# Transformer block: layer norm, causal attention, top-2 gated mixture of experts

A Trainium2 kernel in raw Bass, and a series of changes to it. Each change is traced through the code, then its result is given.

The kernel handles the batches in a software pipeline: one list, STEPS, interleaves the attention of batch b with the expert layers of batch f = b - 1. Each of the four compute engines walks the same list and runs its share of every step, while the sync queue loads x and stores the output. Batch 0 runs only the attention steps, with the weights prepared in between; the last batch ends with the expert steps alone. Matmul results go through two-bank PSUM tensors (`ring`, `st_ps`, `l1_ps`) and the accumulators `acc_ps` and `pv_ps`, and the scalar and vector engines move them into SBUF. Ordering between the engines is by semaphores that only rise, with most targets computed from the batch number and the position of a step in the list.

## The inputs

The reference program's inputs, by name, type and shape:

~~~text
L0_attn_x: float32 [8, 512, 128]
L0_attn_ln_w: float32 [128]
L0_attn_ln_b: float32 [128]
L0_attn_wq: float32 [16, 128, 8]
L0_attn_wk: float32 [16, 128, 8]
L0_attn_wv: float32 [16, 128, 8]
L0_attn_wo: float32 [128, 128]
L0_ffn_W_gate: float32 [128, 8]
L0_ffn_W1: float32 [8, 128, 512]
L0_ffn_b1: float32 [8, 512]
L0_ffn_W2: float32 [8, 512, 128]
L0_ffn_b2: float32 [8, 128]
~~~

## The kernel

This version passes the check below.

~~~python
from contextlib import ExitStack
import concourse.bass as bass
from concourse import mybir
P = 128
F32 = mybir.dt.float32
F32R = mybir.dt.float32r
F16 = mybir.dt.float16
BF16 = mybir.dt.bfloat16
ALU = mybir.AluOpType
ACT = mybir.ActivationFunctionType
X = mybir.AxisListType.X
EPS = 1e-5
MASKED = -1e30
UNITS = 10
def schedule():
    steps, ffn = [], [0]
    def ffn_next(count):
        for _ in range(count):
            k = ffn[0]
            if k == 0:
                steps.append(("XE", 0))
            if k < 32:
                steps.append(("L1", k))
                if k % 4 == 0 and k < 28:
                    steps.append(("XE", k // 4 + 1))
            if 2 <= k < 34:
                steps.append(("L2", k - 2))
            ffn[0] += 1
    def head_tail(h):
        steps.append(("PM", h))
        if h >= 1:
            steps.append(("LO", h - 1))
        if h >= 3:
            steps.append(("PV", h - 3))
            if (h - 3) % 4 == 3:
                steps.append(("ON", (h - 3) // 4))
    def scores(g):
        for u in range(UNITS):
            if g < 4:
                steps.append(("MX", g, u))
            if g >= 1:
                steps.append(("ST", g - 1, u))
                if u % 5 == 4:
                    head_tail(4 * (g - 1) + 2 * (u // 5))
                if u in (1, 6) and 4 * (g - 1) + 2 * (u // 5) - 1 >= 0:
                    head_tail(4 * (g - 1) + 2 * (u // 5) - 1)
            if u % 3 == 2:
                ffn_next(1)
        if g < 4:
            steps.append(("NM", g))
    steps.append(("LN1",))
    steps.append(("ACC0",))
    ffn_next(4)
    steps.append(("YT",))
    ffn_next(2)
    for i in range(4):
        steps.append(("PJ", i))
    ffn_next(2)
    for g in range(4):
        steps.append(("KT", g))
        steps.append(("QT", g))
        if g >= 1:
            steps.append(("QM", g - 1))
        else:
            ffn_next(1)
        scores(g)
    steps.append(("QM", 3))
    scores(4)
    head_tail(15)
    steps.append(("LO", 15))
    ffn_next(2)
    for h in (13, 14, 15):
        steps.append(("PV", h))
    steps.append(("ON", 3))
    ffn_next(1)
    steps.append(("AT",))
    ffn_next(1)
    steps.append(("WO",))
    ffn_next(2)
    steps.append(("X2T",))
    ffn_next(1)
    steps.append(("GT",))
    ffn_next(2)
    steps.append(("MKT",))
    ffn_next(34 - ffn[0])
    steps.append(("OA",))
    steps.append(("OT",))
    return steps
STEPS = schedule()
FFN_STEPS = ("ACC0", "XE", "L1", "L2", "OA", "OT")
RING_STEPS = ("YT", "PJ", "KT", "QT", "MX", "QM", "AT", "WO", "X2T", "GT", "MKT")
RING_AT = {s: n for n, s in enumerate([s for s in STEPS if s[0] in RING_STEPS])}
RING = len(RING_AT)
L1_AT = {s: n for n, s in enumerate([s for s in STEPS if s[0] in ("XE", "L1")])}
L1_USES = len(L1_AT)
assert RING % 2 == 0 and L1_USES % 2 == 0 and sum(s[0] == "L2" for s in STEPS) == 32
def moe_block_kernel(nc, x, ln_w, ln_b, wqkv, wo, w_gate, w1, b1, w2, b2, out):
    B, S, D = x.shape
    E, _, H = w1.shape
    T = S // P
    HEADS, HD = 16, 8
    HG = 4
    R = 32
    C = H // P
    N1 = E * C
    BLK = 10
    SCALE = float(HD) ** -0.5
    VW = 32
    x_t = x.rearrange("b (t p) d -> b p t d", p=P)
    out_t = out.rearrange("b (t p) d -> b p t d", p=P)
    w1_t = w1.rearrange("e d h -> d e h")
    w2_t = w2.rearrange("e (c p) d -> p e c d", p=P)
    with ExitStack() as ctx:
        def sb(name, shape, dt=F32):
            return ctx.enter_context(nc.sbuf_tensor(name, shape, dt))
        def sem(name):
            return ctx.enter_context(nc.semaphore(name))
        ring = ctx.enter_context(nc.psum_tensor("ring", [P, 2, 512], F32))
        st_ps = ctx.enter_context(nc.psum_tensor("st_ps", [P, 2, 512], F32))
        l1_ps = ctx.enter_context(nc.psum_tensor("l1_ps", [P, 2, 512], F32))
        acc_ps = ctx.enter_context(nc.psum_tensor("acc_ps", [P, 512], F32))
        pv_ps = ctx.enter_context(nc.psum_tensor("pv_ps", [P, 512], F32))
        ident = sb("ident", [P, P])
        ident_b = sb("ident_b", [P, P], BF16)
        causal = sb("causal", [P, P], BF16)
        pick = sb("pick", [P, E, P], F32R)
        half_neg = sb("half_neg", [P, T])
        eps = sb("eps", [P, T])
        lnw = sb("lnw", [P, 1])
        lnb = sb("lnb", [P, 1])
        wqkv_s = sb("wqkv_s", [P, 3 * P])
        wo_s = sb("wo_s", [P, D])
        wg_s = sb("wg_s", [P, E])
        b1_s = sb("b1_s", [E, H])
        b2_x = sb("b2_x", [P, D], F32R)
        w1_hi = sb("w1_hi", [P, E, H], F32R)
        w1_lo = sb("w1_lo", [P, E, H], F32R)
        w2_hi = sb("w2_hi", [P, N1, D], F32R)
        w2_lo = sb("w2_lo", [P, N1, D], F32R)
        xb = sb("xb", [P, T, D])
        stats = sb("stats", [P, T, 6])
        mv = sb("mv", [P, T, 2])
        rs = sb("rs", [P, 6, T])
        yn = sb("yn", [P, T, D])
        xn = sb("xn", [P, T, D])
        xr = xn
        y_t = sb("y_t", [P, S])
        qk = sb("qk", [P, T, 2, HEADS, R])
        vr = sb("vr", [P, T, HEADS, HD])
        v_op = sb("v_op", [P, T, HEADS, VW], BF16)
        kz = sb("kz", [P, 2, HG, S], F32R)
        q1 = sb("q1", [P, 2, S], F32R)
        q2 = sb("q2", [P, 2, S], F32R)
        bmax = sb("bmax", [P, HEADS, BLK])
        nmax = sb("nmax", [P, T, HG])
        p32 = sb("p32", [P, 4, BLK * P])
        p_hi = sb("p_hi", [P, 4, BLK * P], F16)
        p_lo = sb("p_lo", [P, 4, BLK * P], F16)
        osum = sb("osum", [P, T * HG, HD])
        rden = sb("rden", [P, T * HG])
        attn = sb("attn", [P, T, HEADS, HD])
        a_t = y_t
        x1 = sb("x1", [P, T, D])
        xn2 = yn
        x2_t = sb("x2_t", [P, S])
        gate = sb("gate", [P, T, E])
        top = sb("top", [P, T, 8])
        gsel = sb("gsel", [P, T, E])
        gexp = sb("gexp", [P, T, E])
        gsum = sb("gsum", [P, T])
        m_tok = sb("m_tok", [P, T, P])
        m_t = sb("m_t", [P, S], F32R)
        xe = sb("xe", [P, 2, S])
        xe_hi = sb("xe_hi", [P, 2, S], F32R)
        xe_lo = sb("xe_lo", [P, 2, S], F32R)
        stage = p32[:, :, 0:H]
        pick_f = p32[:, :, H:H + 2 * P].rearrange("p a (b k) -> p a b k", b=2)
        w1c = xe
        mean_w = attn[:, 0, :, :].rearrange("p h e -> p (h e)")
        b2_f = osum[:, :, :].rearrange("p n e -> p (n e)")
        h_hi = sb("h_hi", [P, 3, S], F32R)
        h_lo = sb("h_lo", [P, 3, S], F32R)
        acc_s = sb("acc_s", [P, S])
        ob = sb("ob", [P, T, D])
        consts_loaded = sem("consts_loaded")
        stage_loaded = [sem(f"stage_loaded{k}") for k in range(4)]
        x_loaded = sem("x_loaded")
        out_stored = sem("out_stored")
        waited_apart = sem("waited_apart")
        tables_set = sem("tables_set")
        consts_built = sem("consts_built")
        b1_scaled = sem("b1_scaled")
        w1_mean = sem("w1_mean")
        w1_centred = sem("w1_centred")
        w_hi_ready = sem("w_hi_ready")
        w_lo_ready = sem("w_lo_ready")
        b2_hi_ready = sem("b2_hi_ready")
        pick_ready = sem("pick_ready")
        stats_ready = sem("stats_ready")
        rs_step = sem("rs_step")
        rstd_ready = sem("rstd_ready")
        xn_ready = sem("xn_ready")
        xr_ready = sem("xr_ready")
        ring_filled = sem("ring_filled")
        y_t_ready = sem("y_t_ready")
        qk_hi_ready = sem("qk_hi_ready")
        qk_lo_ready = sem("qk_lo_ready")
        v1_ready = sem("v1_ready")
        v_rest_ready = sem("v_rest_ready")
        v2_ready = sem("v2_ready")
        v3_ready = sem("v3_ready")
        kz_ready = sem("kz_ready")
        q1_ready = sem("q1_ready")
        q2_ready = sem("q2_ready")
        bmax_ready = sem("bmax_ready")
        nmax_ready = sem("nmax_ready")
        m_cleared = sem("m_cleared")
        m_hi_ready = sem("m_hi_ready")
        m_ready = sem("m_ready")
        st_filled = sem("st_filled")
        exp_ready = sem("exp_ready")
        p_masked = sem("p_masked")
        p_hi_ready = sem("p_hi_ready")
        p_lo_ready = sem("p_lo_ready")
        pv_done = sem("pv_done")
        osum_ready = sem("osum_ready")
        pv_read = sem("pv_read")
        attn_ready = sem("attn_ready")
        a_t_ready = sem("a_t_ready")
        x1_ready = sem("x1_ready")
        xn2_ready = sem("xn2_ready")
        x2_t_ready = sem("x2_t_ready")
        gate_step = sem("gate_step")
        gexp_ready = sem("gexp_ready")
        m_tok_ready = sem("m_tok_ready")
        m_t_ready = sem("m_t_ready")
        xe_ready = sem("xe_ready")
        xe_hi_ready = sem("xe_hi_ready")
        xe_lo_ready = sem("xe_lo_ready")
        acc_begun = sem("acc_begun")
        l1_filled = sem("l1_filled")
        h_hi_ready = sem("h_hi_ready")
        h_lo_ready = sem("h_lo_ready")
        l2_done = sem("l2_done")
        acc_saved = sem("acc_saved")
        ot_filled = sem("ot_filled")
        ob_ready = sem("ob_ready")
        def since(eng, signal, value):
            if not (isinstance(value, int) and value <= 0):
                eng.wait_ge(signal, value)
        def read_by(step, b):
            k, g = step[0], (step[1] if len(step) > 1 else 0)
            return {
                "YT": lambda: (y_t_ready, b + 1),
                "PJ": lambda: (qk_lo_ready, T * b + g + 1),
                "KT": lambda: (kz_ready, HEADS * b + HG * g + HG),
                "QT": lambda: (q1_ready, HG * b + g + 1),
                "QM": lambda: (q2_ready, HG * b + g + 1),
                "MX": lambda: (bmax_ready, 40 * b + UNITS * g + step[2] + 1),
                "AT": lambda: (a_t_ready, b + 1),
                "WO": lambda: (x1_ready, b + 1),
                "X2T": lambda: (x2_t_ready, b + 1),
                "GT": lambda: (gate_step, 8 * b + 1),
                "MKT": lambda: (m_t_ready, b + 1),
                "XE": lambda: (xe_ready, E * b + g + 1),
                "L1": lambda: (h_lo_ready, N1 * b + g + 1),
            }[k]()
        def apart(eng):
            eng.sem_inc(waited_apart, 1)
        def bank_free(eng, at, step, b):
            users = list(at)
            n = at[step] - 2
            if n >= 0:
                eng.wait_ge(*read_by(users[n], b))
            else:
                signal, value = read_by(users[-1], b - 1)
                since(eng, signal, value)
        def ring_full(eng, step, b):
            eng.wait_ge(ring_filled, RING * b + RING_AT[step] + 1)
        def unit(g, u):
            pair, v = u // 5, u % 5
            head = 2 * pair + (1 if v in (2, 3) else 0)
            return pair, v, head
        def run(steps, one, b, f):
            for s in steps:
                one(s, b, f)
        first = [s for s in STEPS if s[0] not in FFN_STEPS]
        last = [s for s in STEPS if s[0] in FFN_STEPS]
        block = ctx.enter_context(nc.Block())
        @block.sync
        def _(sp):
            sp.dma_start(xb[:, :, :], x_t[0]).then_inc(x_loaded, 16)
            for dst, src in ((lnw[:, :], ln_w.rearrange("(d a) -> d a", a=1)), (lnb[:, :], ln_b.rearrange("(d a) -> d a", a=1)),
                             (wqkv_s[:, :], wqkv), (wo_s[:, :], wo), (wg_s[:, :], w_gate),
                             (b1_s[:, :], b1)):
                sp.dma_start(dst, src).then_inc(consts_loaded, 16)
            sp.wait_ge(tables_set, 1)
            for k in range(3):
                sp.dma_start(b2_f[32 * k:32 * k + E, :], b2).then_inc(consts_loaded, 16)
            for n in range(2 * E):
                e = n % E
                if n >= 4:
                    sp.wait_ge(w_lo_ready, n - 3)
                src = w1_t[:, e, :] if n < E else w2_t[:, e, :, :]
                dst = stage[:, n % 4, :] if n < E else stage[:, n % 4, :].rearrange("p (c d) -> p c d", c=C)
                sp.dma_start(dst, src).then_inc(stage_loaded[n % 4], 16)
            def load(b, src):
                sp.wait_ge(xr_ready, b + 1)
                sp.dma_start(xb[:, :, :], src).then_inc(x_loaded, 16)
            def store(f, dst):
                sp.wait_ge(ob_ready, f + 1)
                sp.dma_start(dst, ob[:, :, :]).then_inc(out_stored, 16)
            load(0, x_t[1])
            with sp.Fori(1, B - 1) as b:
                load(b, x_t[bass.ds(b + 1, 1)].rearrange("a p t d -> p (a t) d"))
                store(b - 1, out_t[bass.ds(b - 1, 1)].rearrange("a p t d -> p (a t) d"))
            store(B - 2, out_t[B - 2])
            store(B - 1, out_t[B - 1])
            sp.wait_ge(out_stored, 16 * B)
        @block.gpsimd
        def _(pool):
            g = nc.gpsimd
            g.memset(b2_f[:, :], 0.0).then_inc(tables_set, 1)
            g.memset(ident[:, :], 0.0)
            g.memset(causal[:, :], 0.0)
            g.memset(pick_f, 0.0)
            g.memset(mean_w[:, :], 1.0 / D)
            g.memset(half_neg[:, :], -0.5)
            g.memset(eps[:, :], EPS)
            g.memset(qk[:, :, :, :, :], 0.0)
            g.memset(v_op[:, :, :, 3 * HD:VW], 1.0)
            g.memset(m_tok[:, :, :], 0.0)
            g.memset(kz[:, :, :, :].bitcast(F32), 0.0).then_inc(tables_set, 1)
            pool.wait_ge(tables_set, 2)
            g.affine_select(out=ident[:, :], in_=ident[:, :], compare_op=ALU.not_equal, fill=1.0, base=0,
                            pattern=[[-1, P]], channel_multiplier=1)
            g.affine_select(out=causal[:, :], in_=causal[:, :], compare_op=ALU.is_ge, fill=MASKED, base=0,
                            pattern=[[-1, P]], channel_multiplier=1)
            g.memset(qk[:, :, 1, :, 3 * HD:3 * HD + 2], 1.0)
            g.affine_select(out=pick_f, in_=pick_f, compare_op=ALU.not_equal, fill=1.0, base=0,
                            pattern=[[-2, 4], [-1, 2], [0, P]], channel_multiplier=1).then_inc(tables_set, 1)
            pool.wait_ge(tables_set, 3)
            g.tensor_copy(ident_b[:, :], ident[:, :])
            g.affine_select(out=pick_f, in_=pick_f, compare_op=ALU.not_equal, fill=1.0, base=-32,
                            pattern=[[-2, 4], [-1, 2], [0, P]], channel_multiplier=1).then_inc(consts_built, 1)
            def weights():
                for n in range(2 * E):
                    e = n % E
                    pool.wait_ge(w_hi_ready, n + 1)
                    if n < E:
                        g.tensor_tensor(w1_lo[:, e, :], w1c[:, n % 2, :], w1_hi[:, e, :].bitcast(F32), ALU.subtract).then_inc(w_lo_ready, 1)
                    else:
                        g.tensor_tensor(w2_lo[:, C * e:C * e + C, :], stage[:, n % 4, :].rearrange("p (c d) -> p c d", c=C),
                                        w2_hi[:, C * e:C * e + C, :].bitcast(F32), ALU.subtract).then_inc(w_lo_ready, 1)
            def power(dst, src, n):
                pool.wait_ge(rs_step, n)
                return g.tensor_tensor(dst, src, half_neg[:, :], ALU.pow)
            def one(s, b, f):
                k = s[0]
                if k == "LN1":
                    pool.wait_ge(stats_ready, 4 * b + 2)
                    z = 8 * b
                    g.tensor_tensor(rs[:, 0, :], mv[:, :, 1], eps[:, :], ALU.add).then_inc(rs_step, 1)
                    power(rs[:, 1, :], rs[:, 0, :], z + 1).then_inc(rs_step, 1)
                    pool.wait_ge(rs_step, z + 2)
                    g.tensor_tensor(rs[:, 2, :], rs[:, 1, :], mv[:, :, 1], ALU.mult).then_inc(rs_step, 1)
                    pool.wait_ge(rs_step, z + 3)
                    g.tensor_tensor(rs[:, 3, :], rs[:, 2, :], rs[:, 1, :], ALU.mult).then_inc(rs_step, 1)
                    pool.wait_ge(rs_step, z + 4)
                    g.tensor_tensor(rs[:, 4, :], rs[:, 3, :], eps[:, :], ALU.add).then_inc(rs_step, 1)
                    power(rs[:, 5, :], rs[:, 4, :], z + 5).then_inc(rs_step, 1)
                    pool.wait_ge(rs_step, z + 6)
                    g.tensor_tensor(rs[:, 0, :], rs[:, 5, :], rs[:, 1, :], ALU.mult).then_inc(rstd_ready, 1)
                    pool.wait_ge(xn_ready, b + 1)
                    g.tensor_tensor(xr[:, :, :], xb[:, :, :], xn[:, :, :], ALU.add).then_inc(xr_ready, 1)
                    since(pool, q2_ready, HG * b)
                    apart(pool)
                    g.memset(qk[:, :, 0, :, 3 * HD:3 * HD + 2], 0.0).then_inc(m_cleared, 1)
                elif k == "PJ":
                    if s[1] == T - 1:
                        pool.wait_ge(v2_ready, b + 1)
                        g.tensor_tensor(v_op[:, :, :, 2 * HD:3 * HD], vr[:, :, :, :], v_op[:, :, :, HD:2 * HD],
                                        ALU.subtract).then_inc(v3_ready, 1)
                elif k == "PM":
                    h = s[1]
                    pool.wait_ge(exp_ready, 40 * b + 10 * (h // 4) + 5 * (h % 4 // 2) + 5)
                    apart(pool)
                    v = p32[:, h % 4, 0:T * P].rearrange("p (t s) -> p t s", t=T)
                    g.affine_select(out=v, in_=v, compare_op=ALU.is_ge, fill=0.0, base=0,
                                    pattern=[[0, T], [1, P]], channel_multiplier=-1).then_inc(p_masked, 1)
                elif k == "LO":
                    h = s[1]
                    pool.wait_ge(p_hi_ready, HEADS * b + h + 1)
                    since(pool, pv_done, HEADS * b + h - 3)
                    g.tensor_tensor(p_lo[:, h % 4, :], p32[:, h % 4, :], p_hi[:, h % 4, :], ALU.subtract).then_inc(p_lo_ready, 1)
                elif k == "X2T":
                    pool.wait_ge(stats_ready, 4 * b + 4)
                    g.tensor_tensor(rs[:, 0, :], mv[:, :, 1], eps[:, :], ALU.add).then_inc(rs_step, 1)
                    pool.wait_ge(rs_step, 8 * b + 7)
                    g.tensor_tensor(rs[:, 1, :], rs[:, 0, :], half_neg[:, :], ALU.pow).then_inc(rs_step, 1)
                elif k == "XE":
                    e = s[1]
                    pool.wait_ge(xe_hi_ready, E * f + e + 1)
                    g.tensor_tensor(xe_lo[:, e % 2, :], xe[:, e % 2, :], xe_hi[:, e % 2, :].bitcast(F32), ALU.subtract).then_inc(xe_lo_ready, 1)
            run(first[:6], one, 0, None)
            weights()
            run(first[6:], one, 0, None)
            run(STEPS, one, 1, 0)
            with pool.Fori(2, B) as b:
                run(STEPS, one, b, b - 1)
            run(last, one, None, B - 1)
        @block.scalar
        def _(act):
            a = nc.scalar
            copy = ACT.Copy
            def weights():
                act.wait_ge(consts_built, 1)
                a.activation(pick[:, :, :].rearrange("p (a b) k -> p a b k", b=2), pick_f, copy).then_inc(pick_ready, 1)
                act.wait_ge(consts_loaded, 16 * 9)
                a.activation(b1_s[:, :], b1_s[:, :], copy, scale=-1.0 / D).then_inc(b1_scaled, 1)
                a.activation(b2_x[:, :], b2_f[:, :], copy).then_inc(b2_hi_ready, 1)
                for n in range(2 * E):
                    e = n % E
                    if n < E:
                        act.wait_ge(w1_centred, n + 1)
                        a.activation(w1_hi[:, e, :], w1c[:, n % 2, :], copy).then_inc(w_hi_ready, 1)
                    else:
                        act.wait_ge(stage_loaded[n % 4], 16 * (n // 4 + 1))
                        a.activation(w2_hi[:, C * e:C * e + C, :], stage[:, n % 4, :].rearrange("p (c d) -> p c d", c=C),
                                     copy).then_inc(w_hi_ready, 1)
            def one(s, b, f):
                k = s[0]
                bank = RING_AT.get(s, 0) % 2
                if k == "YT":
                    ring_full(act, s, b)
                    if isinstance(b, int):
                        act.wait_ge(consts_loaded, 16 * 9)
                    a.activation(y_t[:, :], ring[:, bank, :], ACT.Identity, bias=lnb[:, 0:1], scale=lnw[:, 0:1]).then_inc(y_t_ready, 1)
                elif k == "PJ":
                    i = s[1]
                    ring_full(act, s, b)
                    since(act, pv_done, HEADS * b)
                    a.activation(v_op[:, i, :, 0:HD], ring[:, bank, 2 * P:3 * P].rearrange("p (h e) -> p h e", e=HD), copy).then_inc(v1_ready, 1)
                    v = qk[:, i, :, :, 0:HD].rearrange("p k h e -> p (k h) e")
                    a.activation(v.bitcast(F32R), ring[:, bank, 0:2 * P].rearrange("p (h e) -> p h e", e=HD),
                                 copy).then_inc(qk_hi_ready, 1)
                elif k == "KT":
                    g = s[1]
                    ring_full(act, s, b)
                    for hh in range(HG):
                        rows = slice(R * hh, R * hh + R)
                        a.activation(kz[rows, g % 2, hh, :], ring[rows, bank, :], copy).then_inc(kz_ready, 1)
                elif k == "QT":
                    g = s[1]
                    ring_full(act, s, b)
                    a.activation(q1[:, g % 2, :], ring[:, bank, :], copy).then_inc(q1_ready, 1)
                elif k == "QM":
                    g = s[1]
                    ring_full(act, s, b)
                    a.activation(q2[:, g % 2, :], ring[:, bank, :], copy).then_inc(q2_ready, 1)
                elif k == "ST":
                    g, u = s[1], s[2]
                    pair, v, head = unit(g, u)
                    act.wait_ge(st_filled, 40 * b + 10 * g + u + 1)
                    if isinstance(b, int):
                        act.wait_ge(w_lo_ready, 2 * E)
                    since(act, p_lo_ready, HEADS * b + 4 * g + 2 * pair - 2)
                    slot = (4 * g + head) % 4
                    if v in (0, 2):
                        dst, src = p32[:, slot, 0:512], st_ps[:, (10 * g + u) % 2, :]
                    elif v in (1, 3):
                        dst, src = p32[:, slot, 512:1024], st_ps[:, (10 * g + u) % 2, :]
                    else:
                        dst = p32[:, 2 * pair:2 * pair + 2, 1024:1280]
                        src = st_ps[:, (10 * g + u) % 2, :].rearrange("p (h s) -> p h s", h=2)
                    a.activation(dst, src, ACT.Exp, scale=SCALE).then_inc(exp_ready, 1)
                elif k == "AT":
                    ring_full(act, s, b)
                    a.activation(a_t[:, :], ring[:, bank, :], copy).then_inc(a_t_ready, 1)
                elif k == "X2T":
                    ring_full(act, s, b)
                    since(act, xe_ready, E * b)
                    a.activation(x2_t[:, :], ring[:, bank, :], copy).then_inc(x2_t_ready, 1)
                elif k == "GT":
                    act.wait_ge(gate_step, 8 * b + 3)
                    a.activation(gexp[:, :, :], gate[:, :, :], ACT.Exp).then_inc(gexp_ready, 1)
                elif k == "MKT":
                    ring_full(act, s, b)
                    since(act, xe_ready, E * b)
                    a.activation(m_t[:, :], ring[:, bank, :], copy).then_inc(m_t_ready, 1)
                elif k == "XE":
                    e = s[1]
                    act.wait_ge(xe_ready, E * f + e + 1)
                    a.activation(xe_hi[:, e % 2, :], xe[:, e % 2, :], copy).then_inc(xe_hi_ready, 1)
                elif k == "L1":
                    n = s[1]
                    act.wait_ge(l1_filled, L1_USES * f + L1_AT[s] + 1)
                    since(act, l2_done, N1 * f + max(n - 2, 0))
                    a.activation(h_hi[:, n % 3, :], l1_ps[:, L1_AT[s] % 2, :], ACT.Relu).then_inc(h_hi_ready, 1)
                elif k == "OA":
                    act.wait_ge(l2_done, N1 * f + N1)
                    since(act, ot_filled, f)
                    a.activation(acc_s[:, :], acc_ps[:, :], copy).then_inc(acc_saved, 1)
            run(first[:6], one, 0, None)
            weights()
            run(first[6:], one, 0, None)
            run(STEPS, one, 1, 0)
            with act.Fori(2, B) as b:
                run(STEPS, one, b, b - 1)
            run(last, one, None, B - 1)
        @block.vector
        def _(dve):
            v = nc.vector
            def norm_stats(src, z):
                for i in range(T):
                    last = v.bn_stats(stats[:, i, :], src[:, i, :])
                last.then_inc(stats_ready, 1)
                dve.wait_ge(stats_ready, z + 1)
                apart(dve)
                for i in range(T):
                    last = v.bn_aggr(mv[:, i, :], stats[:, i, :])
                last.then_inc(stats_ready, 1)
            def weights():
                dve.wait_ge(b2_hi_ready, 1)
                v.tensor_tensor(b2_x[64:64 + R, :], b2_f[64:64 + R, :], b2_x[64:64 + R, :].bitcast(F32), ALU.subtract).then_inc(b2_hi_ready, 1)
                for e in range(E):
                    dve.wait_ge(w1_mean, e + 1)
                    if e >= 2:
                        dve.wait_ge(w_lo_ready, e - 1)
                    v.tensor_tensor(w1c[:, e % 2, :], stage[:, e % 4, :], l1_ps[:, e % 2, :], ALU.subtract).then_inc(w1_centred, 1)
            def one(s, b, f):
                k = s[0]
                bank = RING_AT.get(s, 0) % 2
                if k == "LN1":
                    dve.wait_ge(x_loaded, 16 * b + 16)
                    since(dve, xn2_ready, b)
                    norm_stats(xb, 4 * b)
                    dve.wait_ge(rstd_ready, b + 1)
                    for i in range(T):
                        v.tensor_scalar(yn[:, i, :], xb[:, i, :], mv[:, i, 0:1], rs[:, 0, i:i + 1], ALU.subtract, ALU.mult)
                    since(dve, x1_ready, b)
                    for i in range(T):
                        last = v.tensor_scalar(xn[:, i, :], xb[:, i, :], mv[:, i, 0:1], rs[:, 1, i:i + 1], ALU.subtract, ALU.mult)
                    last.then_inc(xn_ready, 1)
                elif k == "PJ":
                    i = s[1]
                    dve.wait_ge(qk_hi_ready, T * b + i + 1)
                    v.tensor_tensor(vr[:, i, :, :], ring[:, bank, 2 * P:3 * P].rearrange("p (h e) -> p h e", e=HD),
                                    v_op[:, i, :, 0:HD], ALU.subtract).then_inc(v_rest_ready, 1)
                    v.tensor_copy(qk[:, i, 1, :, HD:2 * HD], qk[:, i, 1, :, 0:HD])
                    v.tensor_copy(qk[:, i, 0, :, 2 * HD:3 * HD], qk[:, i, 0, :, 0:HD])
                    v.tensor_tensor(qk[:, i, 0, :, HD:2 * HD], ring[:, bank, 0:P].rearrange("p (h e) -> p h e", e=HD),
                                    qk[:, i, 0, :, 0:HD], ALU.subtract)
                    v.tensor_tensor(qk[:, i, 1, :, 2 * HD:3 * HD], ring[:, bank, P:2 * P].rearrange("p (h e) -> p h e", e=HD),
                                    qk[:, i, 1, :, 0:HD], ALU.subtract).then_inc(qk_lo_ready, 1)
                    if i == T - 1:
                        dve.wait_ge(v_rest_ready, T * b + T)
                        v.tensor_copy(v_op[:, :, :, HD:2 * HD], vr[:, :, :, :]).then_inc(v2_ready, 1)
                elif k == "MX":
                    g, u = s[1], s[2]
                    pair, w, head = unit(g, u)
                    h = HG * g + head
                    ring_full(dve, s, b)
                    blocks = ring[:, bank, :].rearrange("p (k s) -> p k s", k=4)
                    if w in (0, 2):
                        dst = bmax[:, h, 0:4]
                    elif w in (1, 3):
                        dst = bmax[:, h, 4:8]
                    else:
                        dst = bmax[:, HG * g + 2 * pair:HG * g + 2 * pair + 2, 8:10]
                        blocks = ring[:, bank, :].rearrange("p (h k s) -> p h k s", h=2, k=2)
                    v.tensor_reduce(dst, blocks, X, ALU.max).then_inc(bmax_ready, 1)
                elif k == "NM":
                    g = s[1]
                    dve.wait_ge(bmax_ready, 40 * b + UNITS * g + UNITS)
                    dve.wait_ge(m_cleared, b + 1)
                    hs = slice(HG * g, HG * g + HG)
                    for i, (lo, hi) in enumerate(((7, 8), (8, 10), (4, 7), (0, 4))):
                        last = v.tensor_reduce(nmax[:, i, :], bmax[:, hs, lo:hi], X, ALU.max, negate=True)
                    last.then_inc(nmax_ready, 1)
                    dve.wait_ge(nmax_ready, HG * b + g + 1)
                    v.tensor_copy(qk[:, :, 0, hs, 3 * HD].bitcast(F32R), nmax[:, :, :]).then_inc(m_hi_ready, 1)
                    dve.wait_ge(m_hi_ready, HG * b + g + 1)
                    v.tensor_tensor(qk[:, :, 0, hs, 3 * HD + 1], nmax[:, :, :], qk[:, :, 0, hs, 3 * HD],
                                    ALU.subtract).then_inc(m_ready, 1)
                elif k == "PM":
                    h = s[1]
                    dve.wait_ge(p_masked, HEADS * b + h + 1)
                    since(dve, pv_done, HEADS * b + h - 3)
                    v.tensor_copy(p_hi[:, h % 4, :], p32[:, h % 4, :]).then_inc(p_hi_ready, 1)
                elif k == "ON":
                    g = s[1]
                    dve.wait_ge(pv_done, HEADS * b + HG * g + HG)
                    o = pv_ps[:, :].rearrange("p (n c) -> p n c", c=VW)
                    v.tensor_reduce(osum[:, :, :], o[:, :, 0:3 * HD].rearrange("p n (k e) -> p n e k", k=3), X, ALU.add)
                    v.reciprocal(rden[:, :], o[:, :, 3 * HD]).then_inc(pv_read, 1)
                    dve.wait_ge(pv_read, HG * b + g + 1)
                    for i in range(T):
                        r = rden[:, HG * i:HG * i + HG].rearrange("p (h a) -> p h a", a=1).broadcast_to([P, HG, HD])
                        last = v.tensor_tensor(attn[:, i, HG * g:HG * g + HG, :], osum[:, HG * i:HG * i + HG, :], r, ALU.mult)
                    last.then_inc(attn_ready, 1)
                    dve.wait_ge(attn_ready, HG * b + g + 1)
                elif k == "WO":
                    ring_full(dve, s, b)
                    dve.wait_ge(xr_ready, b + 1)
                    since(dve, acc_begun, b)
                    v.tensor_tensor(x1[:, :, :], ring[:, bank, :].rearrange("p (t d) -> p t d", t=T), xr[:, :, :],
                                    ALU.add).then_inc(x1_ready, 1)
                    dve.wait_ge(x1_ready, b + 1)
                    norm_stats(x1, 4 * b + 2)
                    dve.wait_ge(rs_step, 8 * b + 8)
                    for i in range(T):
                        last = v.tensor_scalar(xn2[:, i, :], x1[:, i, :], mv[:, i, 0:1], rs[:, 1, i:i + 1], ALU.subtract, ALU.mult)
                    last.then_inc(xn2_ready, 1)
                elif k == "GT":
                    z = 8 * b
                    ring_full(dve, s, b)
                    v.tensor_copy(gate[:, :, :], ring[:, bank, 0:T * E].rearrange("p (t e) -> p t e", t=T)).then_inc(gate_step, 1)
                    dve.wait_ge(gate_step, z + 1)
                    apart(dve)
                    for i in range(T):
                        last = v.max(top[:, i, :], gate[:, i, :])
                    last.then_inc(gate_step, 1)
                    dve.wait_ge(gate_step, z + 2)
                    v.tensor_tensor(gsel[:, :, :], gate[:, :, :], top[:, :, 1:2].broadcast_to([P, T, E]), ALU.is_ge)
                    v.tensor_tensor(gate[:, :, :], gate[:, :, :], top[:, :, 0:1].broadcast_to([P, T, E]), ALU.subtract).then_inc(gate_step, 1)
                    dve.wait_ge(gexp_ready, b + 1)
                    v.tensor_tensor(gsel[:, :, :], gexp[:, :, :], gsel[:, :, :], ALU.mult).then_inc(gate_step, 1)
                    dve.wait_ge(gate_step, z + 4)
                    v.tensor_reduce(gsum[:, :], gsel[:, :, :], X, ALU.add).then_inc(gate_step, 1)
                    dve.wait_ge(gate_step, z + 5)
                    v.reciprocal(gsum[:, :], gsum[:, :]).then_inc(gate_step, 1)
                    dve.wait_ge(gate_step, z + 6)
                    v.tensor_tensor(gate[:, :, :], gsel[:, :, :], gsum[:, :].rearrange("p (t a) -> p t a", a=1).broadcast_to([P, T, E]),
                                    ALU.mult).then_inc(gate_step, 1)
                    dve.wait_ge(gate_step, z + 7)
                    v.tensor_scalar(m_tok[:, :, 0:E].bitcast(F32R), gate[:, :, :], 1.0 / E, None, ALU.mult)
                    v.tensor_scalar(m_tok[:, :, 64:64 + E].bitcast(F32R), gate[:, :, :], 1.0 / E, None, ALU.mult).then_inc(gate_step, 1)
                    dve.wait_ge(gate_step, z + 8)
                    v.scalar_tensor_tensor(out=m_tok[:, :, 32:32 + E], in0=gate[:, :, :], scalar=1.0 / E, in1=m_tok[:, :, 0:E],
                                           op0=ALU.mult, op1=ALU.subtract).then_inc(m_tok_ready, 1)
                elif k == "XE":
                    e = s[1]
                    dve.wait_ge(l1_filled, L1_USES * f + L1_AT[s] + 1)
                    dve.wait_ge(x2_t_ready, f + 1)
                    since(dve, xe_lo_ready, E * f + max(e - 1, 0))
                    v.scalar_tensor_tensor(out=xe[:, e % 2, :], in0=x2_t[:, :], scalar=1.0, in1=l1_ps[:, L1_AT[s] % 2, :],
                                           op0=ALU.add, op1=ALU.mult).then_inc(xe_ready, 1)
                elif k == "L1":
                    n = s[1]
                    dve.wait_ge(h_hi_ready, N1 * f + n + 1)
                    since(dve, l2_done, N1 * f + max(n - 2, 0))
                    v.scalar_tensor_tensor(out=h_lo[:, n % 3, :], in0=l1_ps[:, L1_AT[s] % 2, :], scalar=0.0,
                                           in1=h_hi[:, n % 3, :].bitcast(F32), op0=ALU.max, op1=ALU.subtract).then_inc(h_lo_ready, 1)
                elif k == "OT":
                    dve.wait_ge(ot_filled, f + 1)
                    since(dve, out_stored, 16 * f)
                    v.tensor_copy(ob[:, :, :], pv_ps[:, :].rearrange("p (t d) -> p t d", t=T)).then_inc(ob_ready, 1)
            run(first[:6], one, 0, None)
            weights()
            run(first[6:], one, 0, None)
            run(STEPS, one, 1, 0)
            with dve.Fori(2, B) as b:
                run(STEPS, one, b, b - 1)
            run(last, one, None, B - 1)
        @block.tensor
        def _(pe):
            t = nc.tensor
            def weights():
                pe.wait_ge(b1_scaled, 1)
                for e in range(E):
                    pe.wait_ge(stage_loaded[e % 4], 16 * (e // 4 + 1))
                    if e >= 2:
                        pe.wait_ge(w1_centred, e - 1)
                    t.matmul(l1_ps[:, e % 2, :], mean_w[:, :], stage[:, e % 4, :], start=True, stop=False)
                    t.matmul(l1_ps[:, e % 2, :], pick_f[0:E, e // 2, e % 2, :], b1_s[:, :], start=False, stop=True).then_inc(w1_mean, 1)
            def turn(bank, src):
                for i in range(T):
                    last = t.transpose(bank[:, i * P:(i + 1) * P], src(i), ident[:, :])
                return last
            def one(s, b, f):
                k = s[0]
                if s in RING_AT:
                    bank_free(pe, RING_AT, s, b)
                    bank = ring[:, RING_AT[s] % 2, :]
                elif s in L1_AT:
                    bank_free(pe, L1_AT, s, f)
                    bank = l1_ps[:, L1_AT[s] % 2, :]
                if k == "YT":
                    if isinstance(b, int):
                        pe.wait_ge(consts_built, 1)
                        pe.wait_ge(consts_loaded, 16 * 9)
                    pe.wait_ge(xn_ready, b + 1)
                    turn(bank, lambda i: yn[:, i, :]).then_inc(ring_filled, 1)
                elif k == "PJ":
                    i = s[1]
                    pe.wait_ge(y_t_ready, b + 1)
                    t.matmul(bank[:, 0:3 * P], y_t[:, i * P:(i + 1) * P], wqkv_s[:, :], start=True, stop=True).then_inc(ring_filled, 1)
                elif k in ("KT", "QT"):
                    g = s[1]
                    pe.wait_ge(qk_lo_ready, T * b + T)
                    pe.wait_ge(m_cleared, b + 1)
                    which = 1 if k == "KT" else 0
                    turn(bank, lambda i: qk[:, i, which, HG * g:HG * g + HG, :].rearrange("p h r -> p (h r)")).then_inc(ring_filled, 1)
                elif k == "QM":
                    g = s[1]
                    pe.wait_ge(m_ready, HG * b + g + 1)
                    turn(bank, lambda i: qk[:, i, 0, HG * g:HG * g + HG, :].rearrange("p h r -> p (h r)")).then_inc(ring_filled, 1)
                elif k == "MX":
                    g, u = s[1], s[2]
                    pair, v, head = unit(g, u)
                    pe.wait_ge(kz_ready, HEADS * b + HG * g + HG)
                    pe.wait_ge(q1_ready, HG * b + g + 1)
                    def rows(i, head, at):
                        n = (i + 1) * P
                        t.matmul(bank[:, at:at + n], q1[:, g % 2, i * P:(i + 1) * P], kz[:, g % 2, head, 0:n], start=True, stop=False)
                        return t.matmul(bank[:, at + n - P:at + n], ident_b[:, :], causal[:, :], start=False, stop=True)
                    if v in (0, 2):
                        last = rows(3, head, 0)
                    elif v in (1, 3):
                        rows(2, head, 0)
                        last = rows(0, head, 3 * P)
                    else:
                        rows(1, 2 * pair, 0)
                        last = rows(1, 2 * pair + 1, 2 * P)
                    last.then_inc(ring_filled, 1)
                elif k == "ST":
                    g, u = s[1], s[2]
                    pair, v, head = unit(g, u)
                    n = 10 * g + u
                    since(pe, exp_ready, 40 * b + n - 1)
                    pe.wait_ge(q2_ready, HG * b + g + 1)
                    st = st_ps[:, n % 2, :]
                    def cols(j, head, lo, hi, at):
                        return t.matmul(st[:, at:at + (hi - lo) * P], kz[:, g % 2, head, j * P:(j + 1) * P],
                                        q2[:, g % 2, lo * P:hi * P], start=True, stop=True)
                    if v in (0, 2):
                        for j in range(T):
                            last = cols(j, head, j, j + 1, j * P)
                    elif v in (1, 3):
                        cols(0, head, 1, 4, 0)
                        last = cols(2, head, 3, 4, 3 * P)
                    else:
                        cols(1, 2 * pair, 2, 4, 0)
                        last = cols(1, 2 * pair + 1, 2, 4, 2 * P)
                    last.then_inc(st_filled, 1)
                elif k == "PV":
                    h = s[1]
                    pe.wait_ge(p_lo_ready, HEADS * b + h + 1)
                    if h == 0:
                        pe.wait_ge(v3_ready, b + 1)
                        since(pe, ob_ready, b - 1)
                    if h % HG == 0:
                        since(pe, pv_read, HG * b + h // HG)
                    at = {(j, j): j for j in range(T)}
                    at.update({(0, 1): 4, (0, 2): 5, (0, 3): 6, (2, 3): 7, (1, 2): 8, (1, 3): 9})
                    for i in range(T):
                        o = pv_ps[:, (HG * i + h % HG) * VW:(HG * i + h % HG) * VW + 3 * HD + 1]
                        for j in range(i + 1):
                            c = at[(j, i)] * P
                            rhs = v_op[:, j, h, 0:3 * HD + 1]
                            t.matmul(o, p_hi[:, h % 4, c:c + P], rhs, start=(j == 0), stop=False)
                            last = t.matmul(o, p_lo[:, h % 4, c:c + P], rhs, start=False, stop=(j == i))
                    last.then_inc(pv_done, 1)
                elif k == "AT":
                    pe.wait_ge(attn_ready, HG * b + HG)
                    turn(bank, lambda i: attn[:, i, :, :].rearrange("p h e -> p (h e)")).then_inc(ring_filled, 1)
                elif k == "WO":
                    pe.wait_ge(a_t_ready, b + 1)
                    for i in range(T):
                        last = t.matmul(bank[:, i * P:(i + 1) * P], a_t[:, i * P:(i + 1) * P], wo_s[:, :], start=True, stop=True)
                    last.then_inc(ring_filled, 1)
                elif k == "X2T":
                    pe.wait_ge(xn2_ready, b + 1)
                    turn(bank, lambda i: xn2[:, i, :]).then_inc(ring_filled, 1)
                elif k == "GT":
                    pe.wait_ge(x2_t_ready, b + 1)
                    for i in range(T):
                        last = t.matmul(bank[:, i * E:(i + 1) * E], x2_t[:, i * P:(i + 1) * P], wg_s[:, :], start=True, stop=True)
                    last.then_inc(ring_filled, 1)
                elif k == "MKT":
                    pe.wait_ge(m_tok_ready, b + 1)
                    turn(bank, lambda i: m_tok[:, i, :]).then_inc(ring_filled, 1)
                elif k == "XE":
                    e = s[1]
                    pe.wait_ge(m_t_ready, f + 1)
                    pe.wait_ge(pick_ready, 1)
                    t.matmul(bank[:, :], pick[:, e, :], m_t[:, :], start=True, stop=True).then_inc(l1_filled, 1)
                elif k == "ACC0":
                    since(pe, acc_saved, f)
                    pe.wait_ge(m_t_ready, f + 1)
                    pe.wait_ge(x1_ready, f + 1)
                    pe.wait_ge(b2_hi_ready, 2)
                    t.matmul(acc_ps[:, :], b2_x[:, :], m_t[:, :], start=True, stop=False)
                    for i in range(T):
                        last = t.matmul(acc_ps[:, i * P:(i + 1) * P], x1[:, i, :], ident[:, :], start=False, stop=False)
                    last.then_inc(acc_begun, 1)
                elif k == "L1":
                    n = s[1]
                    e, c = n // C, n % C
                    if c == 0:
                        pe.wait_ge(xe_lo_ready, E * f + e + 1)
                        pe.wait_ge(w_lo_ready, 2 * E)
                    w = slice(c * P, c * P + P)
                    t.matmul(bank, w1_lo[:, e, w], xe_hi[:, e % 2, :], start=True, stop=False)
                    t.matmul(bank, w1_hi[:, e, w], xe_lo[:, e % 2, :], start=False, stop=False)
                    t.matmul(bank, w1_hi[:, e, w], xe_hi[:, e % 2, :], start=False, stop=True).then_inc(l1_filled, 1)
                elif k == "L2":
                    n = s[1]
                    pe.wait_ge(h_lo_ready, N1 * f + n + 1)
                    t.matmul(acc_ps[:, :], w2_lo[:, n, :], h_hi[:, n % 3, :], start=False, stop=False)
                    t.matmul(acc_ps[:, :], w2_hi[:, n, :], h_lo[:, n % 3, :], start=False, stop=False)
                    t.matmul(acc_ps[:, :], w2_hi[:, n, :], h_hi[:, n % 3, :], start=False, stop=(n == N1 - 1)).then_inc(l2_done, 1)
                elif k == "OT":
                    pe.wait_ge(acc_saved, f + 1)
                    pe.wait_ge(pv_read, HG * B if b is None else HG * b + HG)
                    since(pe, ob_ready, f)
                    turn(pv_ps, lambda i: acc_s[:, i * P:(i + 1) * P]).then_inc(ot_filled, 1)
            run(first[:6], one, 0, None)
            weights()
            run(first[6:], one, 0, None)
            run(STEPS, one, 1, 0)
            with pe.Fori(2, B) as b:
                run(STEPS, one, b, b - 1)
            run(last, one, None, B - 1)
_INS = ["x", "ln_w", "ln_b", "wqkv", "wo", "w_gate", "w1", "b1", "w2", "b2"]
def kernel(L0_attn_x, L0_attn_ln_w, L0_attn_ln_b, L0_attn_wq, L0_attn_wk, L0_attn_wv, L0_attn_wo,
           L0_ffn_W_gate, L0_ffn_W1, L0_ffn_b1, L0_ffn_W2, L0_ffn_b2):
    import numpy as _np
    import concourse.bacc as _bacc
    from concourse import mybir as _mybir
    from concourse.bass_utils import run_bass_kernel_spmd as _run
    def by_input(w):
        return _np.transpose(_np.asarray(w), (1, 0, 2)).reshape(w.shape[1], -1)
    wqkv = _np.concatenate([by_input(w) for w in (L0_attn_wq, L0_attn_wk, L0_attn_wv)], axis=1)
    given = [L0_attn_x, L0_attn_ln_w, L0_attn_ln_b, wqkv, L0_attn_wo, L0_ffn_W_gate, L0_ffn_W1, L0_ffn_b1, L0_ffn_W2, L0_ffn_b2]
    nc = _bacc.Bacc("TRN2", target_bir_lowering=False, num_devices=1)
    arrays, args = {}, []
    for name, a in zip(_INS, given):
        a = _np.ascontiguousarray(a)
        arrays[f"in_{name}_dram"] = a
        args.append(nc.dram_tensor(f"in_{name}_dram", a.shape, _mybir.dt.from_np(a.dtype), kind="ExternalInput").ap())
    out = nc.dram_tensor("out_dram", arrays["in_x_dram"].shape, _mybir.dt.float32, kind="ExternalOutput").ap()
    moe_block_kernel(nc, *args, out)
    r = _run(nc, [arrays], core_ids=[0])
    return r.results[0]["out_dram"]
~~~

## The check

Each version is built for the chip and then run in the instruction-level simulator with its race detector on. The run must end, and the outputs must be finite and agree with the reference within bounds. A version can fail by a data race (a PSUM bank conflict among them), a semaphore race, a deadlock, NaN or inf, wrong values, a read of memory that it has not written, or a refusal by the build. The simulator fills memory that was never written with NaN and refuses most reads of bytes that still belong to an earlier tile.

## Change 1, to the kernel above

~~~diff
--- before.py
+++ after.py
@@ -405,8 +405,7 @@
             run(first[:6], one, 0, None)
             weights()
             run(first[6:], one, 0, None)
-            run(STEPS, one, 1, 0)
-            with pool.Fori(2, B) as b:
+            with pool.Fori(1, B) as b:
                 run(STEPS, one, b, b - 1)
             run(last, one, None, B - 1)
         @block.scalar
@@ -504,8 +503,7 @@
             run(first[:6], one, 0, None)
             weights()
             run(first[6:], one, 0, None)
-            run(STEPS, one, 1, 0)
-            with act.Fori(2, B) as b:
+            with act.Fori(1, B) as b:
                 run(STEPS, one, b, b - 1)
             run(last, one, None, B - 1)
         @block.vector
@@ -659,8 +657,7 @@
             run(first[:6], one, 0, None)
             weights()
             run(first[6:], one, 0, None)
-            run(STEPS, one, 1, 0)
-            with dve.Fori(2, B) as b:
+            with dve.Fori(1, B) as b:
                 run(STEPS, one, b, b - 1)
             run(last, one, None, B - 1)
         @block.tensor
@@ -819,8 +816,7 @@
             run(first[:6], one, 0, None)
             weights()
             run(first[6:], one, 0, None)
-            run(STEPS, one, 1, 0)
-            with pe.Fori(2, B) as b:
+            with pe.Fori(1, B) as b:
                 run(STEPS, one, b, b - 1)
             run(last, one, None, B - 1)
 _INS = ["x", "ln_w", "ln_b", "wqkv", "wo", "w_gate", "w1", "b1", "w2", "b2"]
~~~

The change drops the unrolled pass run(STEPS, one, 1, 0) on the four compute engines and starts their Fori loops at 1. Two things are to be checked: whether every value that since and bank_free now compute from a register is a valid, correct wait at b = 1 and f = 0, and whether the waits under isinstance(b, int) are needed only in the batch 0 pass.

A register value given to `since` always becomes a wait. At b = 1, `HEADS * b + h - 3` is at least 13, `HEADS * b + 4 * g + 2 * pair - 2` at least 14 and `40 * b + n - 1` at least 39, the same numbers an integer b gives. The lowest values in f, and `b - 1` for ob_ready, are 0; `max(n - 2, 0)` and `max(e - 1, 0)` keep them from going lower, and a wait for 0 is met at once. In `bank_free` the first two ring steps wait for MKT's m_t_ready at 1, which batch 0 supplies. The first two users of L1_AT wait for `N1 * b + g + 1` with -1 and 31, so 32 * -1 + 32 = 0, right for the first expert pass.

The guarded waits are consts_built and consts_loaded in YT and w_lo_ready at `2 * E` in the scalar engine's ST. Each engine passes its own in batch 0, where b is the integer 0, before entering its loop. The semaphores only rise and the constants and weights are prepared no later than batch 0, so batch 1 inherits the order.

Verdict: it passes the check.

Result: the version passed the check.

## Change 2, on top of change 1

~~~diff
--- before.py
+++ after.py
@@ -604,7 +604,6 @@
                     since(dve, acc_begun, b)
                     v.tensor_tensor(x1[:, :, :], ring[:, bank, :].rearrange("p (t d) -> p t d", t=T), xr[:, :, :],
                                     ALU.add).then_inc(x1_ready, 1)
-                    dve.wait_ge(x1_ready, b + 1)
                     norm_stats(x1, 4 * b + 2)
                     dve.wait_ge(rs_step, 8 * b + 8)
                     for i in range(T):
@@ -816,7 +815,8 @@
             run(first[:6], one, 0, None)
             weights()
             run(first[6:], one, 0, None)
-            with pe.Fori(1, B) as b:
+            run(STEPS, one, 1, 0)
+            with pe.Fori(2, B) as b:
                 run(STEPS, one, b, b - 1)
             run(last, one, None, B - 1)
 _INS = ["x", "ln_w", "ln_b", "wqkv", "wo", "w_gate", "w1", "b1", "w2", "b2"]
~~~

The change removes the vector engine's wait on x1_ready before norm_stats(x1, 4 * b + 2) and gives the tensor engine back an unrolled second pass with Fori(2, B). Two things are to be checked: whether the tensor engine still issues the same steps and semaphore counts that the other engines' Fori(1, B) expects, and whether bn_stats reads x1 only after the WO addition has written it.

The tensor engine runs batch 0 from `first`, then `run(STEPS, one, 1, 0)`, then b from 2 to B - 1, then `last`. The other three take b = 1 as the first trip of `Fori(1, B)`. Each pair (b, b - 1) occurs once and in the same order on all four, with 62 ring_filled increments per attention pass and 40 l1_filled increments per expert pass. Banks come from RING_AT and L1_AT, which do not depend on b. This place holds.

In WO the vector engine's addition writes `x1[:, :, :]` and raises x1_ready when it completes. The next instruction on that queue is norm_stats' first `v.bn_stats(stats[:, i, :], src[:, i, :])`, with x1 as src. The waits on ring_filled, xr_ready and acc_begun all stand before the addition, and norm_stats waits for stats_ready only after its four reads.

The Trainium skill's page "VectorE: DVE Perf Modes" states that the drain between two vector instructions does not make a read after write safe. Program order alone therefore leaves the read of `x1` unordered against its write, already in batch 0: a data race.

Verdict: it fails with a data race.

Result: the version failed with a data race.

~~~text
RaceCondition: Single-core race (core 0)
READ(x1) without proper synchronization with prior op WRITE(x1) which is DVE instruction #151, but this READ is only synchronized with DVE instructions through #150.
Prior Instruction I-1795 : DVE TensorTensor wait:S[xr_ready]>=1 out=[dt.float32@x1_set:[[512, 128], [1, 512]]] in=[dt.float32@ring_set:[[1024, 128], [1, 512]], dt.float32@xn_set:[[512, 128], [1, 512]]] op=AluOpType.add  update:S[x1_ready]++1
Current Instruction I-1796 : DVE BNStats out=[dt.float32@stats_set:[[24, 128], [1, 6]]] in=[dt.float32@x1_set:[[512, 128], [1, 128]]] 
~~~

## Change 3, to the kernel above

~~~diff
--- before.py
+++ after.py
@@ -616,8 +616,6 @@
                     z = 8 * b
                     ring_full(dve, s, b)
                     v.tensor_copy(gate[:, :, :], ring[:, bank, 0:T * E].rearrange("p (t e) -> p t e", t=T)).then_inc(gate_step, 1)
-                    dve.wait_ge(gate_step, z + 1)
-                    apart(dve)
                     for i in range(T):
                         last = v.max(top[:, i, :], gate[:, i, :])
                     last.then_inc(gate_step, 1)
~~~

The change removes, in the vector engine's GT step, the wait on gate_step at z + 1 and the apart(dve) between the copy into gate and the v.max calls. Two things are to be checked: whether v.max reads gate only after the tensor_copy has written it, and whether the gate_step increments still match the values that the later waits and bank_free expect.

In GT `v.tensor_copy(gate[:, :, :], ...)` fills gate from the ring bank and raises gate_step when it completes. The next vector instruction is now `v.max(top[:, i, :], gate[:, i, :])` with i = 0, which reads gate. `ring_full(dve, s, b)` stands before the copy and orders only the matmul against it. The next wait, `dve.wait_ge(gate_step, z + 2)`, comes after all four v.max calls. By the Trainium skill's page "VectorE: DVE Perf Modes", the drain after a vector instruction is no data-visibility fence, and a same-engine read after write is not made safe by program order. So v.max reads gate with nothing ordering it after the copy.

The increments themselves are untouched: the copy gives z + 1, v.max z + 2, the subtraction z + 3, and the remaining five reach z + 8. The waits at z + 2 to z + 8, the scalar engine's `8 * b + 3` and the `8 * b + 1` in `read_by` still match, so nothing deadlocks. The first GT, in batch 0, already carries the race on gate.

Verdict: it fails with a data race.

Result: the version failed with a data race.

~~~text
RaceCondition: Single-core race (core 0)
READ(gate) without proper synchronization with prior op WRITE(gate) which is DVE instruction #164, but this READ is only synchronized with DVE instructions through #163.
Prior Instruction I-2286 : DVE TensorCopy wait:S[ring_filled]>=61 out=[dt.float32@gate_set:[[32, 128], [1, 32]]] in=[dt.float32@ring_set:[[1024, 128], [1, 32]]]  update:S[gate_step]++1
Current Instruction I-2287 : DVE Max out=[dt.float32@top_set:[[32, 128], [1, 8]]] in=[dt.float32@gate_set:[[32, 128], [1, 8]]] 
~~~
